# A change to a kernel

A Trainium2 kernel in raw Bass. Each change is traced through the code before it is run; then its result is given, and at the end why.

## The inputs

From the reference program:

~~~python
kernel_name = 'mk_flamingo_gated_d1_seqx_r8_3b58e6'
~~~

The reference program's inputs, by name, type and shape:

~~~text
x: float32 [8, 128, 512]
ctx_4096: float32 [8, 128, 512]
mask_BxSxS2_bk0: bool [8, 128, 128]
g_xattn: float32 [1]
g_ffn: float32 [1]
L0_xattn_position_bias: float32 [32, 128, 128]
L0_xattn_ln_weight: float32 [512]
L0_xattn_w_q: float32 [4096, 512]
L0_xattn_w_k: float32 [4096, 512]
L0_xattn_w_v: float32 [4096, 512]
L0_xattn_w_out: float32 [512, 4096]
L0_ffn_base_W: float32 [512, 512]
L0_ffn_gate_W: float32 [28, 512]
L0_ffn_lora_A: float32 [28, 8, 512]
L0_ffn_lora_B: float32 [28, 512, 8]
~~~

## The kernel

This version passes the check below. Parts that the changes do not touch are left out, as marked.

~~~python
from contextlib import ExitStack
import concourse.bass as bass
from concourse import mybir
F32 = mybir.dt.float32
F32R = mybir.dt.float32r
U8 = mybir.dt.uint8
U32 = mybir.dt.uint32
ALU = mybir.AluOpType
ACT = mybir.ActivationFunctionType
AX = mybir.AxisListType
P = 128
B, S, D = 8, 128, 512
# ... lines 13 to 18 left out
C = D // P
HP = 2
NPH = H // HP
HALF = T // 2
UNITS = HP * 2
BU = B // 2
VC = B // 2
PROJ0 = 2 * UNITS + VC
BANKS = 4
WQ, WK, WV, WO = range(4)
# ... lines 29 to 33 left out
G = B // 2
WARM = 9
LG = 256
NQ = NPH - 1
PRODUCTS = 7
POSTS = 5
COPIES = 3
KPOSTS = 4
AF, SF, TF = 3, 4, 4
FORM = (C // 2) * DH
VG = 4
# ... lines 45 to 50 stand in the diff
        def sb(name, shape, dt=F32):
            return ctx.enter_context(nc.sbuf_tensor(name, shape, dt))
        def sem(name):
            return ctx.enter_context(nc.semaphore(name))
        def bank(name):
            return ctx.enter_context(nc.psum_tensor(name, [P, 512], F32))
        xt_hi, xt_lo = sb("xt_hi", [P, C, T], F32R), sb("xt_lo", [P, C, T], F32R)
        ct_hi, ct_lo = sb("ct_hi", [P, C, T], F32R), sb("ct_lo", [P, C, T], F32R)
        w_hi, w_lo = sb("w_hi", [P, 4, WN], F32R), sb("w_lo", [P, 4, WN], F32R)
        w_raw = sb("w_raw", [P, 4, WN])
# ... lines 61 to 70 left out
        block_sb = sb("block_sb", [P, 2, HP * BU * S])
# ... lines 72 to 94 left out
        blocks = [block_sb[:, t, :].rearrange("p (a n q) -> p a n q", a=NB, n=HP * BU) for t in range(2)]
        block_spill = [nc.dram_tensor(f"block_spill{t}", (P, NB, HP * BU * Q32), F32, kind="Internal").ap() for t in range(2)]
        xt_raw = attn[:, :].rearrange("p (c t) -> p c t", c=C)
# ... lines 98 to 104 left out
        t_raw = [comb_flat[:, 0:2 * HALF].rearrange("p (c s) -> p c s", c=2), comb_flat[:, 2 * HALF:].rearrange("p (c s) -> p c s", c=2),
                 xt_raw[:, 2:4, HALF:], xt_raw[:, 2:4, 0:HALF]]
# ... lines 107 to 109 left out
            return (w_hi, w_lo)[s][:, (WV, WK)[n - 2], :].rearrange("p (c s) -> p c s", c=2)
        k_t, k_v, k_w = (k_buf[:, n, :] for n in range(3))
        first_raw = [block_sb[:, n, :].rearrange("p (c s) -> p c s", c=2) for n in range(2)]
        second_raw = [comb_flat[:, n * 2 * HALF:(n + 1) * 2 * HALF].rearrange("p (c s) -> p c s", c=2) for n in range(2)]
        kt_raw = [first_raw[0], second_raw[1], second_raw[0], first_raw[1]]
        def kt_form_at(s, n):
            k, t = ((0, 1), (0, 0), (1, 0), (1, 1))[n]
            return (xt_hi, xt_lo)[s][:, 2 * k:2 * k + 2, half(t)]
        R11, R21, R22, R12 = WK, WV, WQ, WO
        RING = (WK, WQ, WV, WO)
# ... lines 120 to 127 stand in the diff
        v_12 = block_sb[:, :, :].rearrange("p a (m n) -> p (a m) n", m=2)
        def w_block(slot, j, k):
            return w_raw[:, slot, :].rearrange("p (c j d) -> p c j d", c=C, j=HP)[:, 2 * k:2 * k + 2, j, :]
        def q_raw(i):
            return WK if isinstance(i, int) and i == 0 else WQ
        def s_raw(i):
            return WV if isinstance(i, int) and i == 0 else WO
        def wait_q_raw(engine, i):
            engine.wait_ge(wq_first_in, 16) if isinstance(i, int) and i == 0 else engine.wait_ge(w_in[WQ], i * 16 + 16)
        def columns(t, k, n):
# ... lines 138 to 146 left out
        xn_ps = [score_ps[0], score_ps[1], turn_ps, pv_ps]
# ... lines 148 to 153 left out
        vx_ps, vy_ps = [score_ps[0], score_ps[1], turn_ps, pv_ps], proj_ps
# ... lines 155 to 160 left out
        def v4_ps(g):
            return vy_ps if g == VG - 1 else vx_ps
        k1_ps, k4_ps, k5_ps, k6_ps, k7_ps = proj_ps[0], proj_ps[2], proj_ps[1], turn_ps, pv_ps
        p1_ps, p2_ps, p5_ps, p6_ps = proj_ps[1], proj_ps[2], proj_ps[0], proj_ps[3]
        def half(t):
            return slice(t * HALF, (t + 1) * HALF)
# ... lines 167 to 174 left out
        xt_raw_done, t_done = sem("xt_raw_done"), sem("t_done")
# ... lines 176 to 179 left out
        vw_in = {r: sem(f"vw_in{r}") for r in (R11, R12, R21, R22)}
        vf_hi, vd_lo, vp_lo, v_sums = sem("vf_hi"), sem("vd_lo"), sem("vp_lo"), sem("v_sums")
# ... lines 182 to 185 left out
        kt_done, kt_hi_done, kt_lo_done = sem("kt_done"), sem("kt_hi_done"), sem("kt_lo_done")
# ... lines 187 to 201 left out
        mask_done, comb_done, tanh_done = sem("mask_done"), sem("comb_done"), sem("tanh_done")
        proj_done, proj_copied = sem("proj_done"), sem("proj_copied")
        scores_done, biased, max_done = sem("scores_done"), sem("biased"), sem("max_done")
        exp_done, scaled, probs_done = sem("exp_done"), sem("scaled"), sem("probs_done")
        turned, turn_copied, blocks_done = sem("turned"), sem("turn_copied"), sem("blocks_done")
        block_out, block_in = ([sem(f"block_{n}{t}") for t in range(2)] for n in ("out", "in"))
        pv_done, at_hi_done, at_split = sem("pv_done"), sem("at_hi_done"), sem("at_split")
        out_done, first_share = sem("out_done"), sem("first_share")
        resid_done, shift_done = sem("resid_done"), sem("shift_done")
        xf_done, xf_turned, xf_hi_done, xf_lo_done = sem("xf_done"), sem("xf_turned"), sem("xf_hi_done"), sem("xf_lo_done")
        logits_done, gap_done, e_gap_done = sem("logits_done"), sem("gap_done"), sem("e_gap_done")
# ... lines 213 to 225 stand in the diff
        @block.sync
        def _(sp):
            def load_w(k, p):
                sp.dma_start(w_raw[:, k, :], weights[p, k] if isinstance(p, int)
                             else weights[bass.ds(p, 1), k].rearrange("a p n -> p (a n)")).then_inc(w_in[k], 16)
            def load_x(i):
                sp.dma_start(acc[:, 2 * i:2 * i + 2, :], x[2 * i:2 * i + 2].rearrange("b s d -> s b d")).then_inc(x_in[i], 16)
            def load_ctx(c, t):
                sp.dma_start(ctx_raw[c][:, half(t)], ctx_t[c][:, half(t)]).then_inc(ctx_in[t][c], 16)
            sp.dma_start(w_raw[:, WK, 0:WN // 2], weights[0, WK][:, 0:WN // 2]).then_inc(wk_half_in, 16)
# ... lines 236 to 254 left out
            def load_v_block(g, r):
                sp.dma_start(v_raw(g, r), v_weights[g, (R11, R12, R21, R22).index(r)][:, 0:2 * VN[g]]).then_inc(vw_in[r], 16)
# ... lines 257 to 260 left out
            def load_forms(i):
                sp.wait_ge(qa_lo, i * AF + AF)
                sp.wait_ge(s_step, i * SF + SF)
                load_w(WQ, i + 2)
            def store_q(i, j, t):
                to = q_spill[i + 1] if isinstance(i, int) else q_spill[bass.ds(i + 1, 1)].rearrange("a p j t -> p (a j) t")
                sp.dma_start(to[:, j, half(t)], q_buf[:, j, half(t)]).then_inc(q_stored[j, t], 16)
            def load_block(n, to, k, t):
                sp.dma_start(to, ctx_t[2 * k:2 * k + 2].rearrange("c p t -> p c t")[:, :, half(t)]).then_inc(kc_in[n], 16)
# ... lines 270 to 272 left out
            sp.wait_ge(s_step, SF)
            load_v_block(0, R11)
            sp.wait_ge(qs_lo, SF)
            load_v_block(0, R21)
# ... lines 277 to 288 left out
            sp.wait_ge(t_lo_done, TF)
            load_block(1, second_raw[0], 0, 1)
            load_block(2, second_raw[1], 1, 1)
            sp.wait_ge(proj_copied, PROJ0)
# ... lines 293 to 297 left out
            sp.wait_ge(s_step, NQ * SF)
            load_v_block(0, R22)
            sp.wait_ge(qs_lo, NQ * SF)
            load_v_block(0, R12)
            q_phase(NQ - 1)
            def store_v(g, which, buf, j, t, n):
                h0 = VPAIRS[g][0] * HP * DH + j * VN[g]
                sp.dma_start(v_spill[:, 4 * t + 2 * n:4 * t + 2 * n + 2, h0:h0 + VN[g]],
                             buf[:, 2 * n:2 * n + 2, 0:VN[g]]).then_inc(v_stored[which], 16)
            def after_lo(g, n):
                wait_v_lo(sp, g, n)
            for g in range(VG):
                after_lo(g, 3)
                load_v_block(g + 1, R12) if g < VG - 1 else load_w(WO, 0)
                after_lo(g, 4)
                load_v_block(g + 1, R21) if g < VG - 1 else load_w(WV, NPH)
                for n in range(2):
                    sp.wait_ge(v_copied, g * VCOPIES + 10 + 2 * n)
                    store_v(g, "11", v_11, 0, 0, n)
                    if n == 0:
                        after_lo(g, 5)
                        load_v_block(g + 1, R11) if g < VG - 1 else load_w(WK, 1)
                if g < VG - 1:
                    after_lo(g, 6)
                    load_v_block(g + 1, R22)
# ... lines 323 to 361 left out
            last = VG - 1
# ... lines 363 to 366 left out
            for n in range(2):
                sp.wait_ge(v_last, last * VTILES + 2 * n + 2)
                store_v(last, "22", v_w, 1, 1, n)
            sp.wait_ge(v_post, last * VPOSTS + 14)
            store_v(last, "21a", v_11, 1, 0, 0)
            send_blocks(0, 0)
            sp.wait_ge(v_post, last * VPOSTS + 16)
            store_v(last, "21b", v_11, 1, 0, 1)
# ... lines 375 to 434 left out
        def _(pool):
# ... lines 436 to 442 left out
            def rest(k, p, hi=None, lo=None):
                hi, lo = (w_hi[:, k, :], w_lo[:, k, :]) if hi is None else (hi, lo)
                pool.wait_ge(w_hi_done[k], p + 1)
                pool.tensor_tensor(lo, w_raw[:, k, :], hi.bitcast(F32), ALU.subtract).then_inc(w_lo_done[k], 1)
            def add_mask(p):
                pool.wait_ge(bias_in, (p + 1) * 16)
                for j in range(HP):
                    if isinstance(p, int) and p == 0:
                        pool.wait_ge(kt_lo_done, TF)
                    else:
                        pool.wait_ge(biased, (p - 1) * UNITS + UNITS)
                    pool.tensor_tensor(comb[:, j, :, :], mask_add[:, :, :],
                                       bias_sb[:, j:j + 1, :].to_broadcast([P, B, S]), ALU.add).then_inc(comb_done, 1)
# ... lines 456 to 459 left out
            pool.tensor_tensor(w_lo[:, WV, 0:WN // 2], w_raw[:, WV, 0:WN // 2], w_hi[:, WV, 0:WN // 2].bitcast(F32),
                               ALU.subtract).then_inc(wv_half_lo, 1)
# ... lines 462 to 465 left out
            def s_forms(i):
                s, k = [columns(w_raw, s_raw(i), n) for n in range(SF)], q_raw(i)
# ... lines 468 to 471 left out
                else:
                    pool.wait_ge(qs_hi, i * SF)
                    pool.wait_ge(qs_lo, i * SF)
                pool.tensor_tensor(s[0], w_block(k, 1, 0), w_block(k, 1, 1), ALU.add).then_inc(s_step, 1)
                pool.wait_ge(s_step, i * SF + 1)
                pool.tensor_tensor(s[1], s[0], w_block(k, 0, 0), ALU.subtract).then_inc(s_step, 1)
                pool.tensor_tensor(s[2], w_block(k, 0, 0), w_block(k, 1, 0), ALU.subtract).then_inc(s_step, 1)
                pool.wait_ge(s_step, i * SF + 2)
                pool.tensor_tensor(s[3], w_block(k, 0, 1), s[1], ALU.subtract).then_inc(s_step, 1)
            def rest_s(i, place, n):
                pool.wait_ge(qs_hi, i * SF + (place + 1))
                pool.tensor_tensor(columns(w_lo, WO, n), columns(w_raw, s_raw(i), n), columns(w_hi, WO, n).bitcast(F32),
                                   ALU.subtract).then_inc(qs_lo, 1)
# ... lines 485 to 502 left out
            pool.tensor_tensor(kt_form_at(1, 0), kt_raw[0], kt_form_at(0, 0).bitcast(F32), ALU.subtract).then_inc(kt_lo_done, 1)
            q_phase(NQ - 2)
            def rest_kt(n, place):
                pool.wait_ge(kt_hi_done, place)
                pool.tensor_tensor(kt_form_at(1, n), kt_raw[n], kt_form_at(0, n).bitcast(F32), ALU.subtract).then_inc(kt_lo_done, 1)
            def ks_forms(i):
                s = [columns(w_raw, WQ, n) for n in range(SF)]
# ... lines 510 to 514 left out
                pool.tensor_tensor(s[0], w_block(WK, 1, 0), w_block(WK, 1, 1), ALU.add).then_inc(ks_step, 1)
                pool.wait_ge(ks_step, i * SF + 1)
                pool.tensor_tensor(s[1], s[0], w_block(WK, 0, 0), ALU.subtract).then_inc(ks_step, 1)
                pool.tensor_tensor(s[2], w_block(WK, 0, 0), w_block(WK, 1, 0), ALU.subtract).then_inc(ks_step, 1)
                pool.wait_ge(ks_step, i * SF + 2)
                pool.tensor_tensor(s[3], w_block(WK, 0, 1), s[1], ALU.subtract).then_inc(ks_step, 1)
            def rest_k(i, place, slot, n, raw):
                pool.wait_ge(k_hi, i * PRODUCTS + place)
                pool.tensor_tensor(columns(w_lo, slot, n), raw, columns(w_hi, slot, n).bitcast(F32), ALU.subtract).then_inc(k_lo, 1)
# ... lines 524 to 529 left out
                rest_ka(i, 1, 0, 0, 0)
                rest_ks(i, 2, 0)
                rest_ka(i, 3, 2, 1, 1)
                rest_ks(i, 4, 1)
                rest_ks(i, 5, 2)
                rest_ka(i, 6, 1, 0, 1)
                rest_ks(i, 7, 3)
            def k_last_sum(i):
                pool.wait_ge(k_copied, i * COPIES + 2)
                pool.wait_ge(k_post, i * KPOSTS + 2)
# ... lines 540 to 546 stand in the diff
                pool.tensor_tensor(v_raw(g, R11), v_raw(g, R11), v_raw(g, R21), ALU.subtract).then_inc(v_sums, 1)
                pool.wait_ge(vw_in[R22], 16 * (g + 1))
                pool.wait_ge(v_sums, g * SF + 1)
                pool.tensor_tensor(v_raw(g, R21), v_raw(g, R21), v_raw(g, R22), ALU.add).then_inc(v_sums, 1)
            def v_second_sums(g):
                pool.wait_ge(v_sums, g * SF + 2)
                wait_v_lo(pool, g, 1)
                pool.tensor_tensor(v_raw(g, R21), v_raw(g, R22), v_raw(g, R11), ALU.subtract).then_inc(v_sums, 1)
                wait_v_lo(pool, g, 2)
                pool.wait_ge(v_sums, g * SF + 3)
                pool.tensor_tensor(v_raw(g, R12), v_raw(g, R12), v_raw(g, R21), ALU.subtract).then_inc(v_sums, 1)
            def v_last_sums(g):
                pool.wait_ge(v_copied, g * VCOPIES + 8)
                for m in range(VTILES):
# ... lines 561 to 578 stand in the diff
            add_mask(1)
            k_last_sum(0)
            k_forms(1)
            rest(WO, 0)
            with pool.Fori(1, LAST - 1) as a:
                pool.wait_ge(probs_done, a * UNITS + UNITS)
                add_mask(a + 1)
                k_last_sum(a)
                k_forms(a + 1)
                rest(WO, a)
            pool.wait_ge(probs_done, (LAST - 1) * UNITS + UNITS)
            add_mask(LAST)
# ... lines 591 to 600 left out
        def _(act):
            def lead(k, p, hi=None):
                act.wait_ge(w_in[k], (p + 1) * 16)
                act.activation(w_hi[:, k, :] if hi is None else hi, w_raw[:, k, :], ACT.Copy).then_inc(w_hi_done[k], 1)
            def copy_proj(p, n, i, dst):
                act.wait_ge(proj_done, n + 1 if isinstance(p, int) and p == 0 else v_before(p) + (n + 1))
                act.activation(dst, proj_ps[i][:, :], ACT.Copy).then_inc(proj_copied, 1)
            def q_at(u):
                return qt[:, u % HP, half(u // HP)]
            def k_at(u):
                return kt[:, u % HP, half(u // HP)]
# ... lines 612 to 619 left out
            def lead_at(a, u, hi=at_hi):
                act.wait_ge(pv_done, a * UNITS + (u + 1))
                act.activation(hi[:, u % HP, half(u // HP)], pv_bank(a, u)[:, :], ACT.Copy).then_inc(at_hi_done, 1)
            def raw_xt(i):
                act.wait_ge(xt_lo_done, i + 1)
                act.activation(xt_raw[:, :, i * P:(i + 1) * P], xn_ps[i % G][:, :].rearrange("p (c s) -> p c s", c=C),
                               ACT.Copy).then_inc(xt_raw_done, 1)
            def lead_xt(i):
                act.wait_ge(xt_turned, i + 1)
                act.activation(xt_hi[:, :, i * P:(i + 1) * P], xn_ps[i % G][:, :].rearrange("p (c s) -> p c s", c=C),
                               ACT.Copy).then_inc(xt_hi_done, 1)
            act.wait_ge(pow_const, 1)
            act.activation(warm[:, :], pow_half[:, 0, 0:1], ACT.Exp)
            def lead_ctx(c, t):
                act.wait_ge(ctx_in[t][c], 16)
                act.activation(ct_hi[:, c, half(t)], ctx_raw[c][:, half(t)], ACT.Copy).then_inc(ctx_hi_done, 1)
            act.wait_ge(wk_half_in, 16)
            act.activation(w_hi[:, WK, 0:WN // 2], w_raw[:, WK, 0:WN // 2], ACT.Copy).then_inc(wk_half_hi, 1)
# ... lines 638 to 640 left out
            act.activation(w_hi[:, WK, WN // 2:WN], w_raw[:, WK, WN // 2:WN], ACT.Copy).then_inc(w_hi_done[WK], 1)
# ... lines 642 to 648 left out
            act.activation(w_hi[:, WV, 0:WN // 2], w_raw[:, WV, 0:WN // 2], ACT.Copy).then_inc(wv_half_hi, 1)
            act.activation(w_hi[:, WV, WN // 2:WN], w_raw[:, WV, WN // 2:WN], ACT.Copy).then_inc(w_hi_done[WV], 1)
# ... lines 651 to 655 left out
            act.activation(tanh_g[:, :], gates[:, :], ACT.Tanh).then_inc(tanh_done, 1)
            lead(WQ, 0)
            lead_xt(0)
            lead_xt(1)
            lead_xt(2)
            lead_xt(3)
            copy_proj(0, UNITS + 2, 2, v_dst(2))
            for i in range(G):
                raw_xt(i)
            copy_proj(0, UNITS + 3, 0, q_at(0))
# ... lines 666 to 673 stand in the diff
            def lead_s(i, n):
# ... lines 675 to 695 stand in the diff
            def v_lead(g, n):
                done = g * VFORMS + n - 3
                if done > 0:
                    act.wait_ge(v_prod, done * VTILES)
# ... lines 700 to 707 stand in the diff
                act.activation(dst, ps[:, :], ACT.Copy).then_inc(q_copied, 1)
            def q_phase(i):
                first, last = (isinstance(i, int) and i == k for k in (0, NQ - 1))
                product(i, 1)
# ... lines 712 to 717 stand in the diff
                if first:
                    act.wait_ge(t_lo_done, 2)
                else:
                    act.wait_ge(q_post, i * POSTS)
                copy_product(i, w_copy, p5_ps)
# ... lines 723 to 745 stand in the diff
                lead_a(i + 1, 1, 0, 1)
                product(i, 4)
                lead_a(i + 1, 2, 1, 1)
                product(i, 5)
                lead_s(i + 1, 1)
                product(i, 6)
                lead_s(i + 1, 3)
                product(i, 7)
                lead_s(i + 1, 2)
            q_phase(0)
            with act.Fori(1, NQ - 2) as i:
                q_phase(i)
            lead_kt(0, 1)
            q_phase(NQ - 2)
            q_phase(NQ - 1)
            def v_copies(g, first, dst, ps):
                for m in range(VTILES):
                    act.wait_ge(v_prod, g * (VFORMS * VTILES) + {0: 0, 4: 4, 8: 8}[first] + m + 1)
                    act.activation(dst[:, m, 0:VN[g]], ps[m][:, 0:VN[g]], ACT.Copy).then_inc(v_copied, 1)
            def v_group(g):
# ... lines 766 to 768 left out
                v_copies(g, 0, v_t, vx_ps)
                v_lead(g, 3)
# ... lines 771 to 775 left out
                v_lead(g, 4)
# ... lines 777 to 781 left out
                v_copies(g, 8, v_11, vx_ps)
                v_lead(g, 5)
                v_lead(g, 6)
                if g < VG - 1:
                    for n in range(3):
                        v_lead(g + 1, n)
            for g in range(VG):
                v_group(g)
            def k_form(i, slot, n, raw):
                act.activation(columns(w_hi, slot, n), raw, ACT.Copy).then_inc(k_hi, 1)
            def lead_ka(i, n, j, k):
                k_form(i, WK, n, w_block(WK, j, k))
            def lead_ks(i, n):
                act.wait_ge(ks_step, i * SF + (n + 1))
                k_form(i, WQ, n, columns(w_raw, WQ, n))
            def lead_k(i):
# ... lines 798 to 800 left out
                else:
                    act.wait_ge(v_prod, ((VG - 1) * VFORMS + 5) * VTILES)
# ... lines 803 to 809 left out
            def k_copy(i, n, dst, ps):
                act.wait_ge(k_prod, i * PRODUCTS + n)
                act.activation(dst, ps[:, :], ACT.Copy).then_inc(k_copied, 1)
# ... lines 813 to 833 left out
            act.wait_ge(v_prod, VG * VFORMS * VTILES)
# ... lines 835 to 846 left out
            for k, loads in ((WK, NPH + 1), (WQ, NPH)):
                act.wait_ge(w_in[k], 16 * loads)
                act.activation(w_hi[:, k, :], w_raw[:, k, :], ACT.Copy).then_inc(w_hi_done[k], 1)
# ... lines 850 to 870 left out
            def lead_xf(i):
                act.wait_ge(xf_turned, i + 1)
                act.activation(xt_hi[:, :, i * P:(i + 1) * P], score_ps[i % 2][:, :].rearrange("p (c s) -> p c s", c=C),
                               ACT.Copy).then_inc(xf_hi_done, 1)
# ... lines 875 to 877 left out
            def lead_hg(n):
# ... lines 879 to 881 left out
                act.activation(hgt_hi[:, :, :, :], hgt_ps, ACT.Copy).then_inc(hg_hi_done, 1)
# ... lines 883 to 899 left out
        def _(dve):
# ... lines 901 to 905 left out
            def refine(n, at, kinds):
# ... lines 907 to 910 left out
                ordered(dve.scalar_tensor_tensor(out=r, in0=t, scalar=1.5, in1=r, op0=ALU.add, op1=ALU.mult))
            def variances(at):
                for i in range(at.start, at.stop):
                    ordered(dve.bn_aggr(mean_var[:, i, :], stats[:, i, :]))
                return dve.tensor_scalar(root_of[:, 0, at], mean_var[:, at, 1], EPS, None, ALU.add)
            def rest_ctx(c, t):
                dve.wait_ge(ctx_hi_done, t * C + c + 1)
                dve.tensor_tensor(ct_lo[:, c, half(t)], ctx_raw[c][:, half(t)], ct_hi[:, c, half(t)].bitcast(F32),
                                  ALU.subtract).then_inc(ctx_lo_done, 1)
            def rest_w(k, at, hi_done, lo_done, p=0):
                dve.wait_ge(hi_done, p + 1)
                dve.tensor_tensor(w_lo[:, k, at], w_raw[:, k, at], w_hi[:, k, at].bitcast(F32), ALU.subtract).then_inc(lo_done, 1)
# ... lines 923 to 930 left out
            def rest_xt(i, hi_done, lo_done, banks):
                dve.wait_ge(hi_done, i + 1)
                dve.tensor_tensor(xt_lo[:, :, i * P:(i + 1) * P], banks[i % len(banks)][:, :].rearrange("p (c s) -> p c s", c=C),
                                  xt_hi[:, :, i * P:(i + 1) * P].bitcast(F32), ALU.subtract).then_inc(lo_done, 1)
# ... lines 935 to 941 left out
            def x_variances(g):
# ... lines 943 to 946 left out
                dve.tensor_scalar(root_of[:, 1, at], newton[:, 1, at], EPS, None, ALU.add).then_inc(var_done, 1)
            def norm_x(g, tiles):
                def layer(i):
                    dve.tensor_scalar(acc[:, i, :], acc[:, i, :], mean_var[:, i, 0:1], root[:, 0, i:i + 1],
                                      ALU.subtract, ALU.mult).then_inc(acc_done, 1)
# ... lines 952 to 966 left out
            refine(1, first, 2)
            dve.wait_ge(small_in, 48)
            norm_x(0, range(G // 2))
            ordered(x_stats(3))
            x_variances(1)
            norm_x(0, range(G // 2, G))
            for i in range(G):
                rest_xt(i, xt_hi_done, xt_lo_done, xn_ps)
            refine(2, second, 2)
# ... lines 976 to 985 stand in the diff
            def rest_a(i, n, j, k):
# ... lines 987 to 1005 stand in the diff
                if j is not None and not (isinstance(i, int) and i == 0):
                    dve.wait_ge(q_stored[j, t], i * 16)
# ... lines 1008 to 1021 stand in the diff
                dve.tensor_tensor(kt_raw[into], l, r, ALU.subtract).then_inc(kt_done, 1)
            def q_phase(i):
                last = isinstance(i, int) and i == NQ - 1
                if not last:
                    rest_a(i + 1, 0, 0, 0)
                    rest_a(i + 1, 1, 0, 1)
                dve.wait_ge(q_copied, i * COPIES + 1)
                dve.wait_ge(t_lo_done, TF) if isinstance(i, int) and i == 0 else dve.wait_ge(q_post, i * POSTS)
# ... lines 1030 to 1036 stand in the diff
                post(i, 6, q_buf[:, 0, half(1)], p5_ps[:, :], t_sum, 0, 1)
                post(i, 7, v_sum, p6_ps[:, :], s_copy)
                dve.wait_ge(q_post, i * POSTS + 3)
                post(i, 4, q_buf[:, 1, half(0)], p2_ps[:, :], v_sum, 1, 0)
                dve.wait_ge(q_copied, i * COPIES + 2)
                post(i, 2, q_buf[:, 1, half(1)], w_copy, v_sum, 1, 1)
            q_phase(0)
            dve.wait_ge(mask_in, 16)
            dve.tensor_scalar(mask_add[:, :, :], mask_u8[:, :, :], 1.0, -NEG, ALU.subtract, ALU.mult).then_inc(mask_done, 1)
            ordered(dve.tensor_reduce(row_any[:, :], mask_u8[:, :, :], AX.X, ALU.max))
            with dve.Fori(1, NQ - 5) as i:
                q_phase(i)
            for c in range(4):
                dve.wait_ge(kc_in[c], 16)
            ctx_difference(0, 0, second_raw[0], first_raw[0])
            q_phase(NQ - 5)
            ctx_difference(1, 2, second_raw[1], second_raw[0])
            q_phase(NQ - 4)
            ctx_difference(2, 1, second_raw[1], first_raw[0])
            q_phase(NQ - 3)
# ... lines 1057 to 1062 stand in the diff
                    dve.wait_ge(kt_lo_done, 2)
                dve.tensor_tensor(kt_form_at(1, n), kt_raw[n], kt_form_at(0, n).bitcast(F32), ALU.subtract).then_inc(kt_lo_done, 1)
            def v_add(g, k, m, dst, ps, add, after):
                dve.wait_ge(v_prod, g * (VFORMS * VTILES) + k * VTILES + m + 1)
                if after:
                    dve.wait_ge(v_post, g * VPOSTS + after)
                dve.tensor_tensor(dst[:, m, 0:VN[g]], ps[m][:, 0:VN[g]], add[:, m, 0:VN[g]], ALU.add).then_inc(v_post, 1)
# ... lines 1070 to 1082 stand in the diff
                for m in range(VTILES):
                    v_add(g, 5, m, v_t, vy_ps, v_t, 2 * m + 2)
                dve.wait_ge(v_stored["11"], 32 * g + 32)
                if g < VG - 1:
                    for m in range(VTILES):
                        v_21(g, m)
            for g in range(VG):
                v_group(g)
            def add_bias(a, u):
# ... lines 1092 to 1096 left out
                dve.tensor_tensor(probs[:, u, :, :], score_banks[u][:, :].rearrange("p (b s) -> p b s", b=BU),
                                  comb[:, j, t * BU:(t + 1) * BU, :], ALU.add).then_inc(biased, 1)
# ... lines 1099 to 1118 left out
            def rest_at(a, u, hi=at_hi, lo=at_lo):
                dve.wait_ge(at_hi_done, a * UNITS + (u + 1))
                to = (slice(0, P), u % HP, half(u // HP))
                dve.tensor_tensor(lo[to], pv_bank(a, u)[:, :], hi[to].bitcast(F32), ALU.subtract).then_inc(at_split, 1)
            def add_out(a, b):
                dve.wait_ge(out_done, a * B + (b + 1))
                dve.tensor_tensor(acc[:, b, :], out_banks[b][:, :], acc[:, b, :], ALU.add).then_inc(acc_done, 1)
            def k_posts(i):
                def post(n, dst, ps, add):
                    dve.wait_ge(k_prod, i * PRODUCTS + n)
                    dve.tensor_tensor(dst, ps[:, :], add, ALU.add).then_inc(k_post, 1)
# ... lines 1130 to 1134 left out
                post(3, kt[:, 1, half(0)], k4_ps, k_v)
                post(7, kt[:, 0, half(1)], k5_ps, k_t)
# ... lines 1137 to 1151 left out
            def first_iteration():
                last = VG - 1
                for u in range(UNITS):
                    add_bias(0, u)
                v_21(last, 0)
                normalise(0, 0)
                v_21(last, 1)
                v_21(last, 2)
# ... lines 1160 to 1162 left out
                v_21(last, 3)
# ... lines 1164 to 1182 left out
            def residual(i):
                dve.wait_ge(x2_in[i], 16)
                dve.scalar_tensor_tensor(out=acc[:, i, :], in0=acc[:, i, :], scalar=tanh_g[:, 0:1], in1=x_again[i],
                                         op0=ALU.mult, op1=ALU.add).then_inc(resid_done, 1)
            def last_out(i):
                dve.wait_ge(resid_done, i + 1)
                dve.wait_ge(out_done, (LAST - 1) * B + i + 1)
                dve.scalar_tensor_tensor(out=acc[:, i, :], in0=proj_ps[i % BANKS][:, :], scalar=tanh_g[:, 0:1],
                                         in1=acc[:, i, :], op0=ALU.mult, op1=ALU.add).then_inc(acc_done, 1)
# ... lines 1192 to 1199 left out
            def best(g):
# ... lines 1201 to 1205 left out
                dve.tensor_tensor(gap[:, at], top_v[:, at, 1], top_v[:, at, 0], ALU.subtract).then_inc(gap_done, 1)
# ... lines 1207 to 1210 left out
            def gate(g):
                at = slice(g * G, (g + 1) * G)
                dve.wait_ge(e_gap_done, g + 1)
                ordered(dve.tensor_scalar(gate1[:, at], e_gap[:, at], 1.0, 1.0 / SCALING, ALU.add, ALU.mult))
# ... lines 1215 to 1221 left out
                ordered(dve.tensor_tensor(pick1[:, :, :], pick1[:, :, :], pick2[:, :, :], ALU.add))
# ... lines 1223 to 1228 left out
            def rest_hg(n):
                dve.wait_ge(hg_hi_done, n + 1)
                dve.tensor_tensor(hgt_lo[:, :, :, :], hgt_ps, hgt_hi[:, :, :, :].bitcast(F32),
                                  ALU.subtract).then_inc(hg_lo_done, 1)
            def finish(i):
# ... lines 1234 to 1236 left out
                dve.scalar_tensor_tensor(out=result[:, i % UNITS, :], in0=proj_ps[i % 3][:, :], scalar=tanh_g[:, 1:2],
                                         in1=acc[:, i, :], op0=ALU.mult, op1=ALU.add).then_inc(final_done, 1)
# ... lines 1239 to 1300 left out
        def _(pe):
# ... lines 1302 to 1310 left out
            def q_or_k(u, k, i, each=None):
                act2, j = (xt2, ct2)[k == WK], u % HP
                mm = split_product(proj_ps[i][:, :], lambda s, c: w2[s][:, k, c * HP * DH + j * DH:c * HP * DH + (j + 1) * DH],
                                   lambda s, c: act2[s][:, c, half(u // HP)], C, each)
# ... lines 1315 to 1319 left out
            def v_pair(m, i):
                v_one(2 * m, i)
                v_one(2 * m + 1, i).then_inc(proj_done, 1)
# ... lines 1323 to 1382 left out
            def turn_xn(i):
                pe.wait_ge(xn_done, i + 1)
                if i >= G:
                    pe.wait_ge(xt_lo_done, i - G + 1)
                    pe.wait_ge(xt_raw_done, i - G + 1)
                for c in range(C):
                    mm = pe.transpose(xn_ps[i % G][:, c * P:(c + 1) * P], xn[:, i % G, c * P:(c + 1) * P], ident[:, :])
# ... lines 1390 to 1401 left out
            for t in range(2):
                wait = k_pieces(t)
                for c in range(C):
                    wait(c)
                    for j in range(HP):
                        o = proj_ps[t * HP + j][:, :]
                        at = slice(c * HP * DH + j * DH, c * HP * DH + (j + 1) * DH)
                        for n, (l, r) in enumerate(((0, 0), (1, 0), (0, 1))):
                            mm = pe.matmul(o, w2[l][:, WK, at], ct2[r][:, c, half(t)], start=(c == 0 and n == 0), stop=(c == C - 1 and n == 2))
                        if c == C - 1:
                            mm.then_inc(proj_done, 1)
# ... lines 1413 to 1417 left out
            for m in range(3):
# ... lines 1419 to 1423 left out
                v_one(2 * m + 1, m).then_inc(proj_done, 1)
# ... lines 1425 to 1431 left out
            q_or_k(0, WQ, 0).then_inc(proj_done, 1)
# ... lines 1433 to 1439 left out
            q_or_k(1, WQ, 1, turn_rows).then_inc(proj_done, 1)
            pe.wait_ge(proj_copied, UNITS + 3)
            pe.wait_ge(xt_lo_done, B)
            q_or_k(2, WQ, 2).then_inc(proj_done, 1)
            pe.wait_ge(proj_copied, UNITS + 4)
            q_or_k(3, WQ, 0).then_inc(proj_done, 1)
            v_one(7, 3).then_inc(proj_done, 1)
            a_forms = [[columns(w, WQ, n) for n in range(AF)] for w in (w_hi, w_lo)]
            s_forms = [[columns(w, WO, n) for n in range(SF)] for w in (w_hi, w_lo)]
            A11, A12, A22 = (tuple(f[n] for f in a_forms) for n in range(AF))
            S1, S2, S3, S4 = (tuple(f[n] for f in s_forms) for n in range(SF))
            B11, B21, B22 = (tuple(x[:, 2 * k:2 * k + 2, half(t)] for x in xt2) for k, t in ((0, 0), (1, 0), (1, 1)))
            T1, T2, T3, T4 = (tuple(t_form_at(s, n) for s in range(2)) for n in range(TF))
# ... lines 1453 to 1458 left out
            def q_phase(i):
# ... lines 1460 to 1463 left out
                pe.wait_ge(qs_lo, i * SF + 1)
# ... lines 1465 to 1479 left out
                pe.wait_ge(qs_lo, i * SF + 2)
                if first:
                    pe.wait_ge(t_lo_done, 3)
                    pe.wait_ge(proj_copied, PROJ0)
# ... lines 1484 to 1486 left out
                pe.wait_ge(qs_lo, i * SF + 3)
                pe.wait_ge(q_copied, i * COPIES + 2)
                product(p5_ps, S4, B22, False)
                pe.wait_ge(qs_lo, i * SF + 4)
                if first:
                    pe.wait_ge(t_lo_done, TF)
# ... lines 1493 to 1505 left out
            KS1, KS2, KS3, KS4 = (tuple(columns(w, WQ, n) for w in (w_hi, w_lo)) for n in range(SF))
            KB11, KB21, KB22 = (tuple(x[:, 2 * k:2 * k + 2, half(t)] for x in ct2) for k, t in ((0, 0), (1, 0), (1, 1)))
            KT1, KT2, KT3, KT4 = (tuple(kt_form_at(s, n) for s in range(2)) for n in range(TF))
            VB = {"11": KB11, "21": KB21, "22": KB22}
            def v_product(g, k, x, banks, start, free):
                wait_v_lo(pe, g, k)
                for m in range(VTILES):
                    free(m)
                    for c in range(2):
                        for n, (l, r) in enumerate(((0, 0), (1, 0), (0, 1))):
                            w = v_form(g, r, k)[:, c * VN[g]:(c + 1) * VN[g]]
                            mm = pe.matmul(banks[m][:, 0:VN[g]], x[l][:, c, m * P:(m + 1) * P], w, start=(start and c == 0 and n == 0),
                                           stop=(c == 1 and n == 2), skip_group_check=not start)
                    mm.then_inc(v_prod, 1)
            def copied(g, first):
                return lambda m: pe.wait_ge(v_copied, g * VCOPIES + first + m + 1)
            def posted(g, first, step=1):
                return lambda m: pe.wait_ge(v_post, g * VPOSTS + first + step * m)
# ... lines 1524 to 1530 stand in the diff
                v_product(g, 2, VB["21"], vx_ps, False, copied(g, 0))
                v_product(g, 3, VB["22"], vy_ps, False, copied(g, 4))
                if g == 0:
                    pe.wait_ge(kt_lo_done, 2)
                v_product(g, 4, KT2, vx_ps, True, copied(g, 8))
                if g == 0:
                    pe.wait_ge(kt_lo_done, 3)
                v_product(g, 5, KT3, vy_ps, True, posted(g, 2, 2))
                if g == 0:
                    pe.wait_ge(kt_lo_done, TF)
                if g < VG - 1:
                    v_product(g, 6, KT4, vx_ps, True, posted(g, 1, 2))
# ... lines 1543 to 1546 left out
                v_product(g, 6, KT4, vy_ps, True, posted(g, 9))
# ... lines 1548 to 1707 left out
def kernel(**inputs):
# ... lines 1709 to 1719 left out
    for g, (lo, hi) in enumerate(VPAIRS):
        for n, (j, k) in enumerate(((0, 0), (0, 1), (1, 0), (1, 1))):
            rows = a["L0_xattn_w_v"][lo * HP * DH + j * VN[g]:lo * HP * DH + (j + 1) * VN[g], k * (D // 2):(k + 1) * (D // 2)]
            v_weights[g, n, :, 0:2 * VN[g]] = rows.T.reshape(2, P, VN[g]).transpose(1, 0, 2).reshape(P, 2 * VN[g])
# ... lines 1724 to 1745 left out
~~~

## The check

Each version is built for the chip and then run in the instruction-level simulator with its race detector on. The run must end, and the outputs must be finite and agree with the reference within bounds. A version can fail by a data race, a semaphore race, a deadlock, NaN or inf, wrong values, a read of memory that it has not written, or a refusal by the build. The simulator fills memory that was never written with NaN and refuses most reads of bytes that still belong to an earlier tile.

## Change 1, to the kernel above

~~~diff
--- before.py
+++ after.py
@@ -45,6 +45,7 @@
 VPAIRS = ((1, 5), (5, 9), (9, 13), (13, 16))
 VN = tuple((hi - lo) * DH for lo, hi in VPAIRS)
 VFORMS, VCOPIES, VPOSTS, VTILES = 7, 12, 16, 4
+T_DONE = (G, 2 * G, 3 * G + 1, 2 * G + 1)
 def build(nc, x, ctx_t, weights, v_weights, bias, mask, g_x, g_f, ln_w, out):
     ctx = ExitStack()
     with ctx:
@@ -120,8 +121,13 @@
         V_RAW = (R11, R21, R12, R12, R21, R11, R22)
         def v_raw(g, slot):
             return w_raw[:, slot, 0:2 * VN[g]]
+        def v_form_raw(g, n):
+            return v_first_s1 if g == 0 and n == 1 else v_raw(g, V_RAW[n])
+        def v_sum_at(g, n):
+            return g * SF + ({1: 1, 5: 2, 4: 3, 3: 4} if g == 0 else {5: 1, 1: 2, 4: 3, 3: 4})[n]
         def v_form(g, s, n):
             return (w_hi, w_lo)[s][:, RING[(g * VFORMS + n) % 4], 0:2 * VN[g]]
+        v_first_s1 = block_sb[:, 0, 0:2 * VN[0]]
         v_t = k_buf[:, :, :]
         v_w = attn[:, 4 * HALF:8 * HALF].rearrange("p (m n) -> p m n", m=VTILES)
         v_11 = v_sb[:, :, :].rearrange("p (m b) d -> p m (b d)", m=VTILES)
@@ -213,13 +219,11 @@
         hg_done, hg_turned, hg_hi_done, hg_lo_done = sem("hg_done"), sem("hg_turned"), sem("hg_hi_done"), sem("hg_lo_done")
         ffn_done, final_done = sem("ffn_done"), sem("final_done")
         def v_on_pool(g, n):
-            return n == 1 or (n == 0 and g > 0) or (n == 2 and g == 0)
+            return g > 0 and n < 2
         def v_lo_count(g, n):
             if v_on_pool(g, n):
-                return n if g == 0 else 2 * g + n + 1
-            if g == 0:
-                return 1 if n == 0 else n - 1
-            return 5 * g + n - 1
+                return 2 * (g - 1) + n + 1
+            return 5 * g + n + 1
         def wait_v_lo(engine, g, n):
             engine.wait_ge(vp_lo if v_on_pool(g, n) else vd_lo, v_lo_count(g, n))
         block = ctx.enter_context(nc.Block())
@@ -540,7 +544,7 @@
                 pool.tensor_tensor(kt[:, 1, half(1)], k_w, k_v, ALU.add).then_inc(k_sum, 1)
             def v_rest(g, n):
                 pool.wait_ge(vf_hi, g * VFORMS + n + 1)
-                pool.tensor_tensor(v_form(g, 1, n), v_raw(g, V_RAW[n]), v_form(g, 0, n).bitcast(F32), ALU.subtract).then_inc(vp_lo, 1)
+                pool.tensor_tensor(v_form(g, 1, n), v_form_raw(g, n), v_form(g, 0, n).bitcast(F32), ALU.subtract).then_inc(vp_lo, 1)
             def v_first_sums(g):
                 pool.wait_ge(vw_in[R21], 16 * (g + 1))
                 wait_v_lo(pool, g, 0)
@@ -561,18 +565,16 @@
                     pool.wait_ge(v_post, g * VPOSTS + 9 + m)
                     pool.tensor_tensor(v_w[:, m, 0:VN[g]], v_w[:, m, 0:VN[g]], v_t[:, m, 0:VN[g]], ALU.add).then_inc(v_last, 1)
             rest_kt(1, 2)
-            v_rest(0, 1)
-            v_rest(0, 2)
-            v_second_sums(0)
-            pool.wait_ge(kt_lo_done, TF)
-            pool.wait_ge(mask_done, 1)
-            add_mask(0)
             for g in range(1, VG):
                 v_rest(g, 0)
                 v_first_sums(g)
                 v_rest(g, 1)
                 v_last_sums(g - 1)
                 v_second_sums(g)
+                if g == 1:
+                    pool.wait_ge(kt_lo_done, TF)
+                    pool.wait_ge(mask_done, 1)
+                    add_mask(0)
             k_forms(0)
             v_last_sums(VG - 1)
             pool.wait_ge(probs_done, UNITS)
@@ -666,8 +668,6 @@
             for i in range(G, B):
                 lead_xt(i)
             copy_proj(0, UNITS + 4, 1, q_at(1))
-            for i in range(G, B):
-                raw_xt(i)
             def lead_a(i, n, j, k):
                 wait_q_raw(act, i)
                 act.activation(columns(w_hi, WQ, n), w_block(q_raw(i), j, k), ACT.Copy).then_inc(qa_hi, 1)
@@ -675,21 +675,22 @@
                 act.wait_ge(s_step, i * SF + (n + 1))
                 act.activation(columns(w_hi, WO, n), columns(w_raw, s_raw(i), n), ACT.Copy).then_inc(qs_hi, 1)
             def lead_t(n):
-                act.wait_ge(t_done, (1, 2, 4, 3)[n])
+                act.wait_ge(t_done, T_DONE[n])
                 act.activation(t_form_at(0, n), t_raw[n], ACT.Copy).then_inc(t_hi_done, 1)
             lead_s(0, 0)
+            lead_t(0)
             copy_proj(0, UNITS + 5, 2, q_at(2))
-            lead_t(0)
+            lead_t(1)
             lead_s(0, 1)
             lead_s(0, 3)
             act.wait_ge(proj_done, PROJ0 - 1)
             lead_a(0, 0, 0, 0)
-            lead_t(1)
             lead_t(3)
             lead_a(0, 1, 0, 1)
-            lead_s(0, 2)
             copy_proj(0, UNITS + 6, 0, q_at(3))
             lead_a(0, 2, 1, 1)
+            lead_s(0, 2)
+            lead_t(2)
             def lead_kt(n, place):
                 act.wait_ge(kt_done, place)
                 act.activation(kt_form_at(0, n), kt_raw[n], ACT.Copy).then_inc(kt_hi_done, 1)
@@ -700,8 +701,8 @@
                 if n in (0, 2, 6):
                     act.wait_ge(vw_in[V_RAW[n]], 16 * (g + 1))
                 else:
-                    act.wait_ge(v_sums, g * SF + {5: 1, 1: 2, 4: 3, 3: 4}[n])
-                act.activation(v_form(g, 0, n), v_raw(g, V_RAW[n]), ACT.Copy).then_inc(vf_hi, 1)
+                    act.wait_ge(v_sums, v_sum_at(g, n))
+                act.activation(v_form(g, 0, n), v_form_raw(g, n), ACT.Copy).then_inc(vf_hi, 1)
             def product(i, n):
                 act.wait_ge(q_prod, i * PRODUCTS + n)
             def copy_product(i, dst, ps):
@@ -712,6 +713,8 @@
                 if not first:
                     act.wait_ge(q_post, i * POSTS - 2)
                 copy_product(i, s_copy, p1_ps)
+                if last:
+                    lead_kt(1, 3)
                 if not first and not last:
                     lead_a(i + 1, 0, 0, 0)
                 product(i, 2)
@@ -723,23 +726,21 @@
                 if first:
                     copy_proj(0, PROJ0 - 1, 3, v_dst(3))
                     lead_a(1, 0, 0, 0)
-                    lead_t(2)
                 if not last:
                     lead_s(i + 1, 0)
                 product(i, 3)
                 if first:
-                    act.wait_ge(t_done, TF)
+                    act.wait_ge(t_done, G)
                 else:
                     act.wait_ge(q_stored[0, 0], i * 16)
                 copy_product(i, q_buf[:, 0, half(0)], p1_ps)
                 if last:
-                    lead_kt(1, 3)
                     lead_kt(2, 3)
                     product(i, 4)
                     v_lead(0, 0)
-                    v_lead(0, 1)
                     product(i, 6)
                     lead_kt(3, 4)
+                    v_lead(0, 1)
                     product(i, 7)
                     v_lead(0, 2)
                     return
@@ -976,10 +977,12 @@
             norm_x(1, range(G, B))
             for i in range(G, B):
                 rest_xt(i, xt_hi_done, xt_lo_done, xn_ps)
-            def b_block(k, t):
-                return xt_raw[:, 2 * k:2 * k + 2, half(t)]
-            def t_form(n, l, r, op=ALU.subtract):
-                dve.tensor_tensor(t_raw[n], l, r, op).then_inc(t_done, 1)
+            def tile_ps(i, k):
+                return xn_ps[i % G][:, 2 * k * P:(2 * k + 2) * P].rearrange("p (c s) -> p c s", c=2)
+            def tile_of(raw, i):
+                return raw[:, :, (i - G) * P:(i - G + 1) * P]
+            def t_tile(n, i, l, r):
+                dve.tensor_tensor(tile_of(t_raw[n], i), l, r, ALU.subtract).then_inc(t_done, 1)
             def rest_t(n, place):
                 dve.wait_ge(t_hi_done, place)
                 dve.tensor_tensor(t_form_at(1, n), t_raw[n], t_form_at(0, n).bitcast(F32), ALU.subtract).then_inc(t_lo_done, 1)
@@ -987,19 +990,22 @@
                 dve.wait_ge(qa_hi, i * AF + (n + 1))
                 dve.tensor_tensor(columns(w_lo, WQ, n), w_block(q_raw(i), j, k), columns(w_hi, WQ, n).bitcast(F32),
                                   ALU.subtract).then_inc(qa_lo, 1)
-            dve.wait_ge(xt_raw_done, B)
-            t_form(0, b_block(0, 1), b_block(0, 0))
-            dve.wait_ge(t_done, 1)
-            t_form(1, b_block(1, 1), t_raw[0])
-            dve.wait_ge(t_done, 2)
-            t_form(3, b_block(1, 0), t_raw[1])
+            dve.wait_ge(xt_raw_done, G)
+            for i in range(G, B):
+                t_tile(0, i, tile_ps(i, 0), tile_of(xt_raw[:, 0:2, :], i))
+            for i in range(G, B):
+                dve.wait_ge(t_done, i - G + 1)
+                t_tile(1, i, tile_ps(i, 1), tile_of(t_raw[0], i))
+            dve.wait_ge(t_done, 2 * G)
+            dve.tensor_tensor(t_raw[3], xt_raw[:, 2:4, half(0)], t_raw[1], ALU.subtract).then_inc(t_done, 1)
+            rest_t(0, 1)
             rest_a(0, 0, 0, 0)
-            rest_t(0, 1)
+            for i in range(G, B):
+                t_tile(2, i, tile_ps(i, 1), tile_ps(i, 0))
             rest_a(0, 1, 0, 1)
             rest_a(0, 2, 1, 1)
             rest_t(3, 3)
             rest_t(1, 2)
-            t_form(2, b_block(1, 1), b_block(0, 1))
             rest_t(2, 4)
             def post(i, n, dst, ps, add, j=None, t=None):
                 dve.wait_ge(q_prod, i * PRODUCTS + n)
@@ -1008,14 +1014,25 @@
                 dve.tensor_tensor(dst, ps, add, ALU.add).then_inc(q_post, 1)
             def v_rest(g, n):
                 dve.wait_ge(vf_hi, g * VFORMS + n + 1)
-                dve.tensor_tensor(v_form(g, 1, n), v_raw(g, V_RAW[n]), v_form(g, 0, n).bitcast(F32), ALU.subtract).then_inc(vd_lo, 1)
-            def v_first_sums(g):
-                dve.wait_ge(vw_in[R21], 16 * (g + 1))
+                dve.tensor_tensor(v_form(g, 1, n), v_form_raw(g, n), v_form(g, 0, n).bitcast(F32), ALU.subtract).then_inc(vd_lo, 1)
+            def v_first_s1_sum():
+                dve.wait_ge(kt_lo_done, 1)
+                dve.wait_ge(vw_in[R21], 16)
+                dve.wait_ge(vw_in[R22], 16)
+                dve.tensor_tensor(v_first_s1, v_raw(0, R21), v_raw(0, R22), ALU.add).then_inc(v_sums, 1)
+            def v_first_group():
+                v_rest(0, 1)
+                dve.wait_ge(v_sums, 1)
                 dve.wait_ge(vd_lo, 1)
-                dve.tensor_tensor(v_raw(g, R11), v_raw(g, R11), v_raw(g, R21), ALU.subtract).then_inc(v_sums, 1)
-                dve.wait_ge(vw_in[R22], 16 * (g + 1))
-                dve.wait_ge(v_sums, g * SF + 1)
-                dve.tensor_tensor(v_raw(g, R21), v_raw(g, R21), v_raw(g, R22), ALU.add).then_inc(v_sums, 1)
+                dve.tensor_tensor(v_raw(0, R11), v_raw(0, R11), v_raw(0, R21), ALU.subtract).then_inc(v_sums, 1)
+                dve.wait_ge(v_sums, 2)
+                dve.tensor_tensor(v_raw(0, R21), v_raw(0, R22), v_raw(0, R11), ALU.subtract).then_inc(v_sums, 1)
+                v_rest(0, 2)
+                dve.wait_ge(vd_lo, 3)
+                dve.wait_ge(v_sums, 3)
+                dve.tensor_tensor(v_raw(0, R12), v_raw(0, R12), v_raw(0, R21), ALU.subtract).then_inc(v_sums, 1)
+                v_rest(0, 3)
+                v_rest(0, 4)
             def ctx_difference(n, into, l, r):
                 if n:
                     dve.wait_ge(kt_done, n)
@@ -1030,7 +1047,7 @@
                 post(i, 5, t_sum, p6_ps[:, :], s_copy)
                 if last:
                     v_rest(0, 0)
-                    v_first_sums(0)
+                    v_first_s1_sum()
                 if not last:
                     rest_a(i + 1, 2, 1, 1)
                 dve.wait_ge(q_post, i * POSTS + 1)
@@ -1057,6 +1074,7 @@
             ctx_difference(3, 3, first_raw[1], second_raw[1])
             q_phase(NQ - 2)
             q_phase(NQ - 1)
+            v_first_group()
             for n, place in ((2, 3), (3, 4)):
                 dve.wait_ge(kt_hi_done, place)
                 if n == 2:
@@ -1070,13 +1088,14 @@
             def v_21(g, m):
                 v_add(g, 6, m, v_11, v4_ps(g), v_t, 9 + m)
             def v_group(g):
-                for n in range(2 if g else 3, VFORMS):
+                for n in range(2 if g else 5, VFORMS):
                     v_rest(g, n)
                 dve.wait_ge(v_copied, g * VCOPIES + 4)
                 if g:
                     dve.wait_ge(v_stored["12"], 32 * g)
                 else:
                     dve.wait_ge(kt_lo_done, TF)
+                    dve.wait_ge(vd_lo, v_lo_count(0, 1))
                 for m in range(VTILES):
                     v_add(g, 4, m, v_t, vx_ps, v_t, 0)
                     v_add(g, 3, m, v_12, vy_ps, v_t, 2 * m + 1)
@@ -1524,7 +1543,7 @@
             def stage_a_left(m):
                 pe.wait_ge(*((q_post, NQ * POSTS - 3), (q_copied, NQ * COPIES), (q_post, NQ * POSTS - 1), (q_post, NQ * POSTS - 2))[m])
             def v_group(g):
-                v_product(g, 0, VB["11"], vx_ps, True, posted(g - 1, 13) if g else lambda m: pe.wait_ge(xt_raw_done, B))
+                v_product(g, 0, VB["11"], vx_ps, True, posted(g - 1, 13) if g else lambda m: pe.wait_ge(t_done, T_DONE[2]))
                 if g == 0:
                     pe.wait_ge(kt_lo_done, 1)
                 v_product(g, 1, KT1, vy_ps, True, posted(g - 1, 9) if g else stage_a_left)
~~~

### Trace

1. The diff, hunk by hunk.
   - `T_DONE = (4, 8, 13, 9)` with G=4.
   - `v_form_raw`, `v_sum_at` and `v_first_s1`: the first group's S1 now goes to `block_sb[:, 0, 0:2*VN[0]]`.
   - `v_on_pool` and `v_lo_count` are renumbered.
   - Pool: the first group's rests and sums are removed, and `add_mask(0)` moves behind g==1.
   - ACT: `raw_xt` for tiles 4..7 is dropped. `lead_t` waits on new counts, and `lead_t(2)` moves ahead of `q_phase(0)`.
   - ACT, last phase: `lead_kt(1, 3)` moves up and `v_lead(0, 1)` moves down. The first-phase wait becomes `t_done` ≥ G.
   - DVE: T forms 0, 1 and 2 are made tile by tile from the `xn_ps` banks, and the first group's sums and rests run here.
   - PE: `v_product(0, 0)` waits for `t_done` ≥ 13 instead of `xt_raw_done` ≥ B.

2. `t_done` is counted by hand. DVE issues four tiles of form 0 (1..4), four of form 1 (5..8), form 3 (9), then four tiles of form 2 (10..13). `T_DONE` for n = 0, 1, 2, 3 gives 4, 8, 13, 9, which matches. ACT leads in the order 0, 1, 3, 2, so `rest_t(0,1)`, `rest_t(3,3)`, `rest_t(1,2)` and `rest_t(2,4)` each wait for their own lead. The counts close.

3. Are the tile operands the right blocks? For i=4, `tile_ps(4, 0)` is bank 0, columns 0..255, tokens 512..639. `tile_of(xt_raw[:, 0:2, :], 4)` is tokens 0..127 of the same chunks. That is the old `b_block(0,1)-b_block(0,0)`, and i=7 works alike. `xt_raw_done` ≥ 4 covers the half that is still copied. The banks stay untouched until PE sees `t_done` ≥ 13, after the last of these reads. ACT's own reads of a bank come before DVE's, since `rest_xt(i)` waits for `xt_hi_done`.

4. Operand legality: `t_tile(2, i, tile_ps(i, 1), tile_ps(i, 0))` gives one VectorE instruction two tensor inputs from PSUM. The Trainium skill, on PSUM, states that at most one is allowed and that trn2 reads the second as zeros without an error. T3 would then be B22 instead of B22-B12. This is a real fault by that page. Whether the build refuses it or the simulator imitates it is not shown.

5. The V counts. In group 0 all seven rests are on DVE, so `vd_lo` runs 1..7. For g=1, n=2 gives 8, and for g=2, n=2 gives 13. `vp_lo` gives 1, 2 for g=1 and 3, 4 for g=2. In group 0, `v_sums` reaches S1 at 1, R11 at 2, R21 at 3 and R12 at 4, and the map {1:1, 5:2, 4:3, 3:4} agrees. Pool's first increment in g=1 follows `vf_hi` ≥ 8, which lies behind `v_lead(0,3)` and its wait for 4. No wait can be met by a wrong increment.

6. Does S1 overwrite a live `kt_raw[0]`? `v_first_s1_sum` waits for `kt_lo_done` ≥ 1, raised by Pool after its rest of `kt_raw[0]`. The last DVE read, `ctx_difference(2, ...)`, precedes it, and `ctx_difference(3, ...)` waits for its `kt_done`. Later `v_12` overwrites the same bytes after the added wait `v_lo_count(0, 1)` = 2, which `v_rest(0, 1)` raises. Closed by those two waits.

7. Does `v_first_group` hang? `v_rest(0, 3)` needs `v_lead(0, 3)`, which follows the copies of form 0. PE can make those with `vd_lo` ≥ 1. `v_rest(0, 4)` needs `v_prod` ≥ 4. The remaining kt rests feed `kt_lo_done` 3 and 4, used by PE from form 5 on. No printed cycle appears; lines 766 to 781 are partly left out.

8. Is `lead_kt(1, 3)` too early? It writes `xt_hi[:, 0:2, half(0)]`, which is PE's B11. ACT has already waited for `q_prod` of product 1 in the last phase. `s_copy`, copied from `p1_ps` and added to product 5, fits A11·B11 as that product; the PE line itself is left out. No suspicion is confirmed here.

9. What did the old place of `lead_t(2)` protect? Its destination is `t_form_at(0, 2)`: `(w_hi, w_lo)[s][:, (WV, WK)[n - 2], :]`, so the whole slot `w_hi[:, WV, :]`. Before, it stood behind `copy_proj(0, PROJ0 - 1, 3, v_dst(3))`, which waits for `proj_done` ≥ 12 (PROJ0 = 2·4+4). Now the preceding waits in ACT order are `proj_done` ≥ PROJ0-1 = 11, `copy_proj(0, UNITS + 6, ...)` with `proj_done` ≥ 11, `wq_first_in`/`s_step` conditions, and `t_done` ≥ 13.

10. Which PE instructions remain after 11? PE ends the projections with `q_or_k(3, WQ, 0).then_inc(proj_done, 1)` and then `v_one(7, 3).then_inc(proj_done, 1)`. Counting K 4, V 3, Q 4 makes Q's last one 11 and this V product 12. `v_one` is the first pair's V projection, and its weights are the WV slot that ACT prepared as `w_hi[:, WV, ...]`. Its body is left out, but the slot role is plain from the names. So at `proj_done` = 11 PE has yet to read WV.

11. Does some indirect chain order them? `t_done` 10..13 come from DVE, which here waits on `qa_hi`, `t_hi_done`, `xt_raw_done` and its own `t_done`; none of these needs `v_one(7, 3)`. `lead_s(0, 2)` waits on Pool's `s_step`, whose printed steps use raw weights; lines 468 to 471 are left out. PE and ACT run on independent queues, as the Trainium skill's architecture overview says: without a semaphore between them, access to one memory is a hazard. ACT thus writes `w_hi[:, WV, :]` while PE may still read it in `v_one(7, 3)`. The later `copy_proj(0, PROJ0 - 1, ...)` wait comes after the write and cannot help.

12. Is the lo half safe? `rest_t(2, 4)` waits only for `t_hi_done` ≥ 4 and then writes `w_lo[:, WV, :]`, so it inherits the same exposure.

13. Weighing: the unordered write of the WV slot exists on every schedule as a missing edge, and occurs early, before any output. The two-PSUM operand is a second fault, giving wrong values or a refusal depending on behaviour not shown. The forecast is a data race at `lead_t(2)` against `v_one(7, 3)`, with a build refusal as the alternative.

Verdict before the run: it fails with a data race (chance of passing: 8 in 100).

### Result

The version was refused by the build.

~~~text
AssertionError: tensor_tensor: in0 and in1 cannot both be in PSUM; an instruction reads at most one non-scalar input from PSUM (copy one to SBUF first)
  line 1762, in kernel: build(nc, *args, out)
  line 900, in build: @block.vector
  line 1004, in _: t_tile(2, i, tile_ps(i, 1), tile_ps(i, 0))
  line 985, in t_tile: dve.tensor_tensor(tile_of(t_raw[n], i), l, r, ALU.subtract).then_inc(t_done, 1)
~~~

## Trying a fix

Step 4 found it: the assertion at line 1004 names `t_tile(2, i, tile_ps(i, 1), tile_ps(i, 0))`, in0 and in1 both PSUM. One block must pass through SBUF, and `t_raw[2]` is free for it. The missing wait of steps 9 to 12 before `lead_t(2)` is mended too.

~~~diff
--- before.py
+++ after.py
@@ -691,4 +691,5 @@
             lead_a(0, 2, 1, 1)
             lead_s(0, 2)
+            act.wait_ge(proj_done, PROJ0)
             lead_t(2)
             def lead_kt(n, place):
@@ -1002,5 +1003,6 @@
             rest_a(0, 0, 0, 0)
             for i in range(G, B):
-                t_tile(2, i, tile_ps(i, 1), tile_ps(i, 0))
+                ordered(dve.tensor_copy(tile_of(t_raw[2], i), tile_ps(i, 0)))
+                t_tile(2, i, tile_ps(i, 1), tile_of(t_raw[2], i))
             rest_a(0, 1, 0, 1)
             rest_a(0, 2, 1, 1)
~~~

Each VectorE instruction now has one PSUM input, and `t_done` still ends at 13. The copy relies on `ordered`, whose body is left out but whose uses show it likely orders the next read. The wait for `proj_done` 12 puts `lead_t(2)` after `v_one(7, 3)`, which needs nothing later from ACT as far as printed, so no deadlock is expected. A fault in the moved first V group could still be hidden; passing is somewhat likelier than not. Chance of passing: 66 in 100.

The patched version passed the check.

The run confirms that the patched version builds and passes; it was not run on a chip. The patch cures the operand fault: B12 goes through `t_raw[2]`, and the tile form of the change stays. It gives up the direct read of B12 alone, for four more copies, each under `ordered`, whose body is left out and was guessed at. The added `proj_done` wait gives up the overlap of `lead_t(2)` with `v_one(7, 3)`; no run tested it alone. Form 2 could also be made, up to rounding, as `t_raw[1]` minus the B11 block, both in SBUF.

## Why change 1 failed

The deciding rule is the builder's, and the PSUM page of the Trainium skill gives the same limit for VectorE: at most one tensor input of an instruction lies in PSUM.

Forms 0 and 1 keep to it, because their second operand is a slice of `xt_raw` or `t_raw[0]`, both views of SBUF. Before the change form 2 did too: it subtracted two `xt_raw` blocks that ACT had copied out of the banks.

On a chip. The build refuses this version, so no program exists and nothing reaches a chip.

The trace in hindsight. Step 4 found the line and the rule; step 13 went wrong. It left "wrong values or a refusal depending on behaviour not shown" below a data race. A refusal comes while the kernel is being built, so it precedes any race. An operand that breaks a stated hardware limit, legible from `tile_ps`, `xn_ps` and the call, should have been ranked first. The page says that the hardware reports no error for such a read; the message shows that the builder does refuse it. These speak of different stages, and step 4 left the second open.

The race of steps 9 to 12 was never run by itself. Its counts hold: `copy_proj(0, UNITS + 6, ...)` waits for `proj_done` of 11, and `v_one(7, 3)` is the twelfth increment. The patched version waits for 12 before `lead_t(2)`, and `rest_t(2, 4)` is covered through `t_hi_done`, so its pass does not show whether the check would have reported the race. That `v_one(7, 3)` reads `w_hi[:, WV, :]` remains likely, its body being left out.

To carry over. When a VectorE instruction is written or changed to read PSUM, check that at most one of its tensor inputs is there. For `tensor_tensor` the builder refuses a violation, as the message shows, so rank it ahead of any fault that needs a run.
